# A change to a kernel

A Trainium2 kernel in raw Bass. Each change is traced through the code before it is run; then its result is given, and at the end why.

## The inputs

The reference program's inputs, by name, type and shape:

~~~text
x: float32 [3125, 128]
src: int32 [50000]
dst: int32 [50000]
edge_attr_128: float32 [50000, 128]
edge_type_6: int32 [50000]
node_type_3: int32 [3125]
L0_gnn_Wk: float32 [2, 3, 128, 128]
L0_gnn_Wq: float32 [2, 3, 128, 128]
L0_gnn_Wv: float32 [2, 3, 128, 128]
L0_gnn_Wa: float32 [2, 3, 128, 128]
L0_gnn_W_att: float32 [2, 4, 6, 32, 32]
L0_gnn_W_msg: float32 [2, 4, 6, 32, 32]
L0_gnn_pri: float32 [2, 4, 6]
L0_gnn_skip: float32 [2, 3]
L0_gnn_ln_g: float32 [2, 128]
L0_gnn_ln_b: float32 [2, 128]
L0_gnn_agg_w: float32 [2]
L0_gnn_agg_g: float32 [128]
L0_gnn_agg_b: float32 [128]
L1_gnn_Wq: float32 [128, 128]
L1_gnn_bq: float32 [128]
L1_gnn_Wk: float32 [128, 128]
L1_gnn_bk: float32 [128]
L1_gnn_Wv: float32 [128, 128]
L1_gnn_bv: float32 [128]
L1_gnn_Wo: float32 [128, 128]
L1_gnn_bo: float32 [128]
L1_gnn_Wc: float32 [128, 8]
L1_gnn_bc: float32 [8]
L1_gnn_W1: float32 [128, 512]
L1_gnn_b1: float32 [512]
L1_gnn_W2: float32 [512, 128]
L1_gnn_b2: float32 [128]
L1_gnn_g1: float32 [128]
L1_gnn_be1: float32 [128]
L1_gnn_g2: float32 [128]
L1_gnn_be2: float32 [128]
~~~

## The kernel

This version passes the check below. Parts that the changes do not touch are left out, as marked.

~~~python
import math
from contextlib import ExitStack
import numpy as np
import concourse.bass as bass
from concourse import mybir
from concourse.alu_op_type import AluOpType as ALU
F32 = mybir.dt.float32
BF16 = mybir.dt.bfloat16
I32 = mybir.dt.int32
ACT = mybir.ActivationFunctionType
X = mybir.AxisListType.X
P = 128
D = 128
# ... lines 14 to 16 left out
CH = 7
# ... lines 18 to 23 left out
STEPS = TILES + BLOCKS - 1
TAIL = -(-STEPS // CH) - CHUNKS
LAG = -(-(CH + BLOCKS - 1) // CH) - 1
GROUP = 5
GROUPS = BLOCKS // GROUP
QUAD = 4
QUADS = TILES // QUAD
QUAD_LAG = -(-(QUAD + BLOCKS - 1) // QUAD) - 1
BANKS = QUAD_LAG + 1
QUAD_LAPS = QUADS // BANKS
QUAD_TAIL = STEPS // QUAD - QUADS
# ... lines 35 to 40 stand in the diff
EPS = 1e-5
HID = 4 * D
ROWS = ["ln_g0", "ln_g1", "ln_b0", "ln_b1", "agg_g", "agg_b", "bq", "bk", "bv", "bo", "b2", "g1", "be1", "g2", "be2"]
SCAN_LEN = 2 * CH
SCANS = TILES // SCAN_LEN
SCAN_ROWS = SCANS * HEADS0
# ... lines 47 to 50 left out
ROW = 2 * D + HEADS0
# ... lines 52 to 54 left out
class Group:
    def __init__(self, block, first, end, whole):
        self.block, self.first, self.end, self.whole = block, first, end, whole
        self.lo = max(0, int(edges_below(first, -1) // P))
        self.hi = REAL - 1 if end >= NODES else min(REAL - 1, int(edges_below(end, 1) // P))
        self.tiles = self.hi - self.lo + 1
        self.rows = self.tiles * HEADS0
# ... lines 62 to 78 left out
GROUPS_OF = make_groups()
# ... lines 80 to 86 left out
        tiles = range(q * QUAD, min(q * QUAD + QUAD, REAL))
# ... lines 88 to 100 left out
def wait(eng, sem, count):
    if not isinstance(count, int) or count > 0:
        eng.wait_ge(sem, count)
# ... lines 104 to 127 left out
def path_words(nc, eng, table, c, steps, per=CH):
# ... lines 129 to 154 left out
        self.base, self.n, self.per = self.start + i * per, 0, per
# ... lines 156 to 167 left out
    def sb(self, name, shape, dt=F32):
        return self.stack.enter_context(self.nc.sbuf_tensor(f"{self.name}_{name}", shape, dt))
    def ps(self, name, shape, dt=F32):
        return self.stack.enter_context(self.nc.psum_tensor(f"{self.name}_{name}", shape, dt))
    def sem(self, name):
        self.sems.append(self.nc.alloc_semaphore(f"{self.name}_{name}"))
        return self.sems[-1]
    def block(self):
        return self.nc.Block()
def load_inputs(nc, g):
    with Phase(nc, "load") as p:
# ... lines 179 to 198 left out
        with p.block() as block:
# ... lines 200 to 204 left out
            def _(act):
# ... lines 206 to 210 left out
                nc.scalar.activation(skipe[:], skip[:], ACT.Exp, scale=-1.0).then_inc(expd, 1)
                act.wait_ge(made, 2)
                nc.scalar.activation(small[:, 4:6], small[:, 2:4], ACT.Exp, accum_out=small[:, 6:7]).then_inc(expd, 1)
# ... lines 214 to 289 left out
def count_keys(nc, g, groups, before, name):
    G = groups
# ... lines 292 to 333 left out
def count_blocks(nc, g, starts, name):
    G, CT = BLOCKS, 2 * CH
    pairs = TILES // (2 * CT)
    with Phase(nc, name) as p:
# ... lines 338 to 340 left out
        sums = p.ps("sums", [P, 512])
# ... lines 342 to 369 left out
def place_keys(nc, g, groups, before, name, records_to=None, positions=None, edge_attributes=False):
    G = groups
    CT = 2 * CH if 2 * CH * G <= 512 else CH
    pairs = TILES // (2 * CT)
    with Phase(nc, name) as p:
# ... lines 375 to 385 left out
        chain, turn = p.sem("chain"), p.sem("turn")
# ... lines 387 to 395 left out
        with p.block() as block:
# ... lines 397 to 435 left out
            if edge_attributes:
# ... lines 437 to 446 left out
                def _(act):
                    with act.Fori(0, pairs) as i:
                        for h in range(2):
                            act.wait_ge(rows_out[h], i * 32)
                            for k in range(pieces):
                                act.wait_ge(ea_used[h][k // 2], i * 2 + k % 2 + 1)
                                nc.scalar.activation(edge_row[:, h, k * piece:(k + 1) * piece], edge_sums[k][0:HEADS1, 0:piece],
                                                     ACT.Identity, bias=g.bc[:]).then_inc(ea_kept[h], 1)
                            act.wait_ge(ea_kept[h], i * pieces + pieces)
                            for q in range(2):
                                act.dma_start(g.edge_rows[q, bass.ds(i * 2 + h, 1)].rearrange("c h l -> (c h) l"),
                                              edge_row[q * HEADS0:(q + 1) * HEADS0, h, :]).then_inc(rows_out[h], 16)
                    for h in range(2):
                        act.wait_ge(rows_out[h], pairs * 32)
            if records_to is not None:
                @block.scalar
                def _(act):
                    with act.Fori(0, pairs) as i:
                        for h in range(2):
                            act.wait_ge(scattered[h], i * (16 * CT))
                            act.sem_inc(turn, 1)
                            nc.scalar.copy(rec[:, h], g.rec[:, bass.ds((i * 2 + h) * CT, CT), :]).then_inc(copied[h], 1)
# ... lines 469 to 489 left out
def path_table(nc, g, starts, table, name):
    with Phase(nc, name) as p:
        made, counted = p.sem("made"), p.sem("counted")
        B, S = BLOCKS, STEPS
# ... lines 494 to 501 left out
        small, node, tiles = p.ps("small", [P, 512]), p.ps("node", [P, 512]), p.ps("tiles", [P, 512])
# ... lines 503 to 650 left out
def typed_tables(nc, g, layer, x, name, keys_at=0):
    with Phase(nc, name) as p:
        xm = p.sb("xm", [P, TYPES, D])
        xt = p.sb("xt", [P, TYPES, D])
        kvq = p.sb("kvq", [P, 3, D])
        tab = p.sb("tab", [P, RELS, 2, D])
        pt, pk, pvq = p.ps("pt", [P, 512]), p.ps("pk", [P, 512]), p.ps("pvq", [P, 512])
        pr = [p.ps(f"pr{j}", [P, 512]) for j in range(4)]
        masked, turned, xt_ready, projected = p.sem("masked"), p.sem("turned"), p.sem("xt_ready"), p.sem("projected")
        kvq_ready, related, tab_ready = p.sem("kvq_ready"), p.sem("related"), p.sem("tab_ready")
        tab_out, chain = p.sem("tab_out"), p.sem("chain")
        rest = p.sb("rest", [P, 1, D])
        half = RELS - 4
        with p.block() as block:
            @block.vector
            def _(dve):
                v, ch = nc.vector, Chain(dve, chain)
                def mask(b):
# ... lines 669 to 687 left out
            def _(pe):
# ... lines 689 to 695 left out
                def project(b):
# ... lines 697 to 753 left out
def local_targets(nc, g, name):
    T = TILES // 4
    with Phase(nc, name) as p:
        rows = p.sb("rows", [1, 2, STEPS])
# ... lines 758 to 761 left out
        tile_b, node_b, turned, picked, count = (p.ps(n, [P, 512]) for n in ("tile_b", "node_b", "turned", "picked", "count"))
# ... lines 763 to 794 left out
def turn_edge_scores(nc, g, name, to_columns):
    J, G, R, L = SCAN_LEN, 7, SCAN_ROWS, SCAN_LEN * P
    JG = J // G
    with Phase(nc, name) as p:
        rows = p.sb("rows", [R, L])
        columns = p.sb("columns", [P, J, SCANS, HEADS0])
        bank = [p.ps(f"bank{j}", [P, 512]) for j in range(G)]
# ... lines 802 to 804 left out
        with p.block() as block:
            @block.sync
            def _(sp):
                for q in range(2):
# ... lines 809 to 811 left out
                    else:
                        sp.wait_ge(made, (q + 1) * (1 + G))
                        sp.dma_start(in_dram[q], rows[:]).then_inc(moved, 16)
# ... lines 815 to 844 left out
def sort_edge_scores(nc, g):
    copy_over(nc, g.by_edge.rearrange("(t p) w -> p t w", p=P), g.edge_sc[:], "by_edge_out")
    with Phase(nc, "by_edge_in") as p:
        idx, rows = p.sb("idx", [P, 2, CH], I32), p.sb("rows", [P, 2, CH, HEADS1])
        indexed, turn = p.sem("indexed"), p.sem("turn")
        gathered, kept = [p.sem(f"gathered{h}") for h in range(2)], [p.sem(f"kept{h}") for h in range(2)]
        with p.block() as block:
            @block.scalar
            def _(act):
                with act.Fori(0, PAIRS) as i:
                    for h in range(2):
                        act.wait_ge(gathered[h], i * (16 * CH))
                        act.sem_inc(turn, 1)
                        nc.scalar.copy(idx[:, h, :], g.number[:, bass.ds((i * 2 + h) * CH, CH)]).then_inc(indexed, 1)
# ... lines 859 to 870 left out
            def _(dve):
                with dve.Fori(0, PAIRS) as i:
                    for h in range(2):
                        dve.wait_ge(gathered[h], i * (16 * CH) + 16 * CH)
                        dve.sem_inc(turn, 1)
                        nc.vector.tensor_copy(g.edge_sc[:, bass.ds((i * 2 + h) * CH, CH), :], rows[:, h]).then_inc(kept[h], 1)
# ... lines 877 to 900 left out
        for k, (_, _, node, slot) in enumerate(words):
# ... lines 902 to 908 left out
def gather_scores(nc, g, heads, with_values, tab, idx, near, name):
    H = heads
    W = 2 * D if with_values else D
    with Phase(nc, name) as p:
# ... lines 913 to 922 left out
        per = 16 * QUAD
# ... lines 924 to 926 left out
        with p.block() as block:
            @block.scalar
            def _(act):
                def quad(i, j, parity):
                    n = i * BANKS + j
                    ones.keep(act, multiplied, n, parity).then_inc(ones.copied, 1)
                    if not in_tail(i):
                        wait(act, gathered[j], i * per)
                        act.sem_inc(turn, 1)
                        nc.scalar.copy(cur[:, j, :], idx[:, bass.ds(n * QUAD, QUAD)]).then_inc(indexed, 1)
# ... lines 937 to 1007 left out
def segment_bounds(nc, g, name):
    H, J, G, R = HEADS0, SCAN_LEN, 7, SCAN_ROWS
    JG, L = J // G, J * P
    with Phase(nc, name) as p:
        seg = p.sb("seg", [R, L])
        columns = p.sb("columns", [P, J, SCANS, H])
        bank = [p.ps(f"bank{j}", [P, 512]) for j in range(G)]
# ... lines 1015 to 1043 left out
def segment_softmax(nc, g, group, name, scale=None):
    H = HEADS0
    J = SCAN_LEN
    G = 7
    JG = J // G
    L = J * P
    R = SCAN_ROWS
    with Phase(nc, name) as p:
# ... lines 1052 to 1061 left out
        bank = [p.ps(f"bank{j}", [P, 512]) for j in range(G)]
# ... lines 1063 to 1070 left out
        with p.block() as block:
# ... lines 1072 to 1076 left out
            def _(dve):
                v, ch = nc.vector, Chain(dve, made)
                if scale is not None:
                    v.tensor_scalar(by_scan[:], heads, scale, None, ALU.mult).then_inc(dve_note, 1)
# ... lines 1081 to 1160 left out
            def _(act):
# ... lines 1162 to 1166 left out
                nc.scalar.activation(seg[:], a[:], ACT.Exp).then_inc(act_done, 1)
# ... lines 1168 to 1172 left out
def aggregate(nc, g, table, name, weighted):
    width = D if weighted else MSG
    with Phase(nc, name) as p:
# ... lines 1176 to 1180 left out
        sums = p.ps("sums", [P, 7 * 512])
        blocks_of_sums = sums[:, 0:BLOCKS * D].rearrange("p (b d) -> p b d", d=D)
        landed = [p.sem(f"landed{j}") for j in range(RING)]
        cleared, zeroed, ready, marked, stepped = (p.sem(n) for n in ("cleared", "zeroed", "ready", "marked", "stepped"))
# ... lines 1185 to 1191 left out
        with p.block() as block:
# ... lines 1193 to 1224 left out
            else:
                @block.gpsimd
                def _(pool):
                    def weigh(i, j, steps):
                        pool.wait_ge(landed[j], i * 16 + 16)
                        rows = ring[:, j].rearrange("p t (h d) -> p t h d", h=HEADS0)
                        w = g.score[:, bass.ds((i * RING + j) * CH, CH), 0:HEADS0]
                        nc.gpsimd.tensor_tensor(rows, rows, spread(w, 3, D // HEADS0), ALU.mult)\
                            .then_inc(ready, 1)
                    laps(pool, weigh, tail=False, peel=False)
            @block.vector
            def _(dve):
# ... lines 1237 to 1240 left out
                def mark(i, j, steps):
# ... lines 1242 to 1249 left out
                    for k, (_, slot, node, _) in enumerate(path_words(nc, dve, table, c, steps)):
                        if k < VECTOR_STEPS:
                            ins = v.tensor_scalar(oh[:, h, k, :], flat(blocks[:, bass.ds(node, 1), :]),
# ... lines 1253 to 1260 left out
                v.tensor_copy(g.agg[:], blocks_of_sums).then_inc(kept, 1)
                dve.wait_ge(kept, 1)
            @block.tensor
            def _(pe):
                pe.wait_ge(cleared, 1)
                for j in range(7):
                    nc.tensor.matmul(sums[:, j * 512:(j + 1) * 512], zeros[:, 0:P], zeros[:], start=True, stop=True).then_inc(zeroed, 1)
                def chunk(i, j, steps):
                    c, h = i * RING + j, j % slots_of_ones
                    pe.wait_ge(marked, c + 1)
                    if weighted and not in_tail(i):
                        pe.wait_ge(ready, c + 1)
                    pe.sem_inc(turn, 1)
                    for k, (_, slot, node, _) in enumerate(path_words(nc, pe, table, c, steps)):
                        mm = nc.tensor.matmul(flat(blocks_of_sums[:, bass.ds(node, 1), :]), oh[:, h, k, :],
                                              flat(slots[:, bass.ds(slot, 1), 0:D]), start=False, stop=True, skip_group_check=True)
                    mm.then_inc(stepped, 1)
                laps(pe, chunk)
def make_plan(tables):
# ... lines 1280 to 1286 stand in the diff
            put(u + d, stage, k)
        soften = u + 5
        w = max(u + 4, weigh)
        for i in range(len(grp.parts())):
            put(w + i, "weigh", k, i)
# ... lines 1292 to 1304 stand in the diff
    for _i in range(len(_g.parts())):
        PART_AT[_k, _i] = len(PART_AT)
PARTS_TO = [PART_AT[k, len(g.parts()) - 1] + 1 for k, g in enumerate(GROUPS_OF)]
QUAD_PARTS = [max(PART_AT[k, i] + 1 for k, g in enumerate(GROUPS_OF) for i, (q, _, _) in enumerate(g.parts()) if q == Q)
              for Q in range(QUADS)]
BLOCK_PARTS = [max(PARTS_TO[k] for k, g in enumerate(GROUPS_OF) if g.block == b) for b in range(BLOCKS)]
SPLIT = [k for k, g in enumerate(GROUPS_OF) if not g.whole]
OH_RING = 74
HOTS = 3
WAYS = 32 + HEADS0
def make_oh_ring():
    at, old, pos = [], [], 0
    held = []
    for q, (_, n) in enumerate(QUAD_STEPS):
# ... lines 1319 to 1327 left out
def check_plan(plan):
    slot = {s: u for u, stages in plan.items() for s in stages}
# ... lines 1330 to 1342 left out
        def sb(name, shape, dt=F32):
            return stack.enter_context(nc.sbuf_tensor(f"win_{name}", shape, dt))
        n = len(GROUPS_OF)
        self.near = sb("near", [P, NEAR], BF16)
        self.mask = sb("mask", [P, n, P + 1], BF16)
        self.all = sb("all", [WAYS, n, MOST], BF16)
        self.only = sb("only", [P, len(SPLIT), P], BF16)
# ... lines 1350 to 1352 left out
def prepare_windows(nc, g, w):
    BANKS_OF = 4
    with Phase(nc, "windows") as p:
        steps, base = p.sb("steps", [P, NEAR], I32), p.sb("base", [P, NEAR])
        before, after = p.sb("before", [P, TILES], I32), p.sb("after", [P, TILES], I32)
# ... lines 1358 to 1363 left out
        bank = [p.ps(f"bank{h}", [P, 512]) for h in range(BANKS_OF)]
# ... lines 1365 to 1371 left out
        def keep(copy, k, done):
# ... lines 1373 to 1376 left out
            copy(w.mask[0:R, k, P:P + 1], b[0:R, 2 * P - 1:2 * P]).then_inc(done, 1)
        with p.block() as block:
# ... lines 1379 to 1429 left out
            def _(pe):
# ... lines 1431 to 1435 left out
                for k, grp in enumerate(GROUPS_OF):
# ... lines 1437 to 1439 left out
                    for a in range(2):
                        mm = t_.transpose(b[0:R, a * P:(a + 1) * P], spreads[:, a, at].rearrange("p t h -> p (t h)"), g.ident[:])
                    if k in SPLIT:
                        mm = t_.transpose(b[0:R, 2 * P:3 * P], limits[:, SPLIT.index(k), 0:grp.tiles].rearrange("p t h -> p (t h)"),
                                          g.ident[:])
                    mm.then_inc(turned, 1)
def stream_layer(nc, g, w, layer, x, y, tab_in, tab_out):
    tables = tab_out is not None
    plan = make_plan(tables)
# ... lines 1449 to 1451 left out
    with Phase(nc, f"stream{layer}") as p:
# ... lines 1453 to 1456 left out
        score = p.sb("score", [P, TILES, HEADS0])
# ... lines 1458 to 1462 left out
        carry = p.sb("carry", [P, 2])
        car = p.sb("car", [WAYS, MOST + 1])
        den = p.sb("den", [P, 2, HEADS0])
        agg, aggt = p.sb("agg", [P, D]), p.sb("aggt", [P, D])
# ... lines 1467 to 1475 stand in the diff
        turned_oh = p.ps("turned_oh", [P, WIDEST * P], BF16)
        sums = [p.ps(f"sums{h}", [P, 512]) for h in range(2)]
        soft = p.ps("soft", [P, 512])
        node_a, node_b = p.ps("node_a", [P, 512]), p.ps("node_b", [P, 512])
# ... lines 1480 to 1482 left out
        turned_s, ended, picked, carried, returned, lowered, raised, turned_p, kept_p, weighed, heated, added = (
            p.sem(n) for n in ("turned_s", "ended", "picked", "carried", "returned", "lowered", "raised", "turned_p", "kept_p",
                               "weighed", "heated", "added"))
        divided, turned_a, kept_a, rested, mixed, updated, spread_out, rooted, normed = (
            p.sem(n) for n in ("divided", "turned_a", "kept_a", "rested", "mixed", "updated", "spread_out", "rooted", "normed"))
        masked, turned_x, kept_x, projected, kept_kvq, related, tab_ready, tab_sent = (
            p.sem(n) for n in ("masked", "turned_x", "kept_x", "projected", "kept_kvq", "related", "tab_ready", "tab_sent"))
        chain, ready, parted = p.sem("chain"), p.sem("ready"), p.sem("parted")
        tiles_of = lambda q: range(q * QUAD, min(q * QUAD + QUAD, REAL))
        filled = lambda q: (q // SLOTS) * 16 * QUAD + 16 * len(tiles_of(q))
        at_ring = lambda t: t % (SLOTS * QUAD)
        kept_to = [0]
        for grp in GROUPS_OF:
            kept_to.append(kept_to[-1] + len(ring_runs(grp)))
        with p.block() as block:
# ... lines 1498 to 1507 left out
            def _(pe):
# ... lines 1509 to 1525 left out
                def stage(name, k, i=0):
                    if name in ("scores", "ends", "back", "probs"):
                        grp = GROUPS_OF[k]
                        R, T = grp.rows, grp.tiles
                    if name == "scores":
                        pe.wait_ge(summed, grp.hi // QUAD + 1)
                        wait(pe, lowered, k)
                        wait(pe, kept_p, kept_to[k])
                        t_.transpose(soft[0:R, 0:P], score[:, grp.lo:grp.hi + 1, :].rearrange("p t h -> p (t h)"), g.ident[:])\
                            .then_inc(turned_s, 1)
                    elif name == "ends":
# ... lines 1537 to 1540 left out
                    elif name == "back":
# ... lines 1542 to 1546 left out
                    elif name == "probs":
                        pe.wait_ge(raised, k + 1)
                        t_.transpose(soft[:, 2 * P:2 * P + R], expo[0:R, :], g.ident[0:R, 0:R]).then_inc(turned_p, 1)
                    elif name == "sum":
                        q, t0, t1 = GROUPS_OF[k].parts()[i]
                        n, b = PART_AT[k, i], GROUPS_OF[k].block
# ... lines 1553 to 1559 stand in the diff
                            mm = t_.matmul(sums[b % 2][:, 0:D + HEADS0], hot[:, n % HOTS, t - t0, :], ring[:, at_ring(t), D:ROW],
                                           start=(first and t == GROUPS_OF[k].lo), stop=(final and t == GROUPS_OF[k].hi))
# ... lines 1562 to 1579 stand in the diff
                            for t in range(TYPES):
                                wt = g.typed(a, layer + 1, t)
# ... lines 1582 to 1599 stand in the diff
                turn(0)
                for q in range(QUADS + 1):
                    for j in range(4):
                        if q < QUADS and j < len(tiles_of(q)):
                            if j == 0:
# ... lines 1605 to 1613 left out
            def _(dve):
                v, ch = nc.vector, Chain(dve, chain)
# ... lines 1616 to 1630 left out
                def reduce(q):
                    n = len(tiles_of(q))
                    dve.wait_ge(scored, q + 1)
                    v.tensor_reduce(score[:, q * QUAD:q * QUAD + n, :],
                                    prod[:, q % 2, 0:n].rearrange("p t (h d) -> p t h d", h=HEADS0), X, ALU.add).then_inc(summed, 1)
# ... lines 1636 to 1641 left out
                def stage(name, k, i=0):
                    if name in ("scores", "ends", "back"):
                        grp = GROUPS_OF[k]
# ... lines 1645 to 1657 left out
                    elif name == "back":
                        dve.wait_ge(returned, k + 1)
                        for a, one in enumerate((tile_of, tile_of[:, ::-1])):
# ... lines 1661 to 1670 left out
                    elif name == "weigh":
                        q, t0, t1 = GROUPS_OF[k].parts()[i]
                        at = slice(at_ring(t0), at_ring(t0) + t1 - t0 + 1)
                        dve.wait_ge(kept_p, kept_to[k + 1])
                        rows = lambda a: ring[:, at, a * D:(a + 1) * D].rearrange("p t (h d) -> p t h d", h=HEADS0)
                        v.tensor_tensor(rows(1), rows(0), spread(ring[:, at, 2 * D:ROW], 3, D // HEADS0), ALU.mult).then_inc(weighed, 1)
                    elif name == "divide":
                        dve.wait_ge(added, BLOCK_PARTS[k])
                        ch(v.tensor_scalar(den[:, 0], sums[k % 2][:, D:D + HEADS0], 0.5, None, ALU.max))
                        ch(v.reciprocal(den[:, 1], den[:, 0]))
                        wait(dve, turned_a, k)
                        v.tensor_tensor(agg[:].rearrange("p (h d) -> p h d", h=HEADS0),
                                        sums[k % 2][:, 0:D].rearrange("p (h d) -> p h d", h=HEADS0),
                                        spread(den[:, 1], 2, D // HEADS0), ALU.mult).then_inc(divided, 1)
                    elif name == "update":
# ... lines 1686 to 1692 stand in the diff
                            else:
                                to.then_inc(updated, 1)
                                dve.wait_ge(updated, k + 1)
                        ch(v.bn_stats(parts[:], new[:]))
                        wait(dve, rooted, k)
                        v.bn_aggr(mv[:], parts[:]).then_inc(spread_out, 1)
                    elif name == "normalise":
                        dve.wait_ge(rooted, k + 1)
                        ch(v.reciprocal(std[:, 1:2], std[:, 0:1]))
                        ch(v.scalar_tensor_tensor(shifted_new[:], new[:], mv[:, 0:1], g.row(f"ln_g{layer}"), ALU.subtract, ALU.mult))
                        v.scalar_tensor_tensor(y[:, k, :], shifted_new[:], std[:, 1:2], g.row(f"ln_b{layer}"), ALU.mult, ALU.add)\
                            .then_inc(normed, 1)
                    elif name == "project":
                        dve.wait_ge(kept_kvq, k + 1)
                        part = lambda a: g.q_parts[:, k:k + 1, a, :]
                        q = kvq[:, 2:3, :]
                        ch(v.tensor_scalar(part(0), q, 1.0, None, ALU.mult))
                        ch(v.tensor_tensor(left[:], q, part(0), ALU.subtract))
                        ch(v.tensor_scalar(part(1), left[:], 1.0, None, ALU.mult))
                        v.tensor_tensor(part(2), left[:], part(1), ALU.subtract).then_inc(parted, 1)
                def side(u):
                    for s in plan.get(u, ()):
# ... lines 1715 to 1723 stand in the diff
                    side(4 * q)
                    if q:
                        multiply(q - 1)
                    side(4 * q + 1)
                    if q:
# ... lines 1729 to 1735 left out
                dve.wait_ge(normed, BLOCKS)
                if tables:
                    dve.wait_ge(parted, BLOCKS)
            @block.scalar
            def _(act):
                s = nc.scalar
                def keep_turned(q):
# ... lines 1743 to 1745 left out
                    s.copy(oht[:, q % 2, 0:n * P], turned_oh[:, 0:n * P]).then_inc(copied, 1)
                def stage(name, k, i=0):
                    if name == "back":
                        R = GROUPS_OF[k].rows
                        act.wait_ge(lowered, k + 1)
                        wait(act, turned_p, k)
                        s.activation(expo[0:R], fw[0:R], ACT.Exp).then_inc(raised, 1)
                    elif name == "probs":
# ... lines 1754 to 1756 left out
                        for t0, t1 in ring_runs(GROUPS_OF[k]):
                            c = 2 * P + (t0 - GROUPS_OF[k].lo) * HEADS0
                            n = t1 - t0 + 1
                            s.copy(ring[:, at_ring(t0):at_ring(t0) + n, 2 * D:ROW],
                                   soft[:, c:c + n * HEADS0].rearrange("p (t h) -> p t h", h=HEADS0)).then_inc(kept_p, 1)
                    elif name == "weigh":
# ... lines 1763 to 1765 left out
                        act.wait_ge(marked, q + 1)
                        wait(act, added, n - HOTS + 1)
                        s.copy(hot[:, n % HOTS, 0:t1 - t0 + 1, :], oh[:, first:first + t1 - t0 + 1, :]).then_inc(heated, 1)
                    elif name == "turn_sums":
                        wait(act, updated, k)
# ... lines 1771 to 1810 stand in the diff
                    side(4 * q)
                    if q + 1 < QUADS:
                        keep_turned(q + 1)
                    for j in range(1, 4):
# ... lines 1815 to 1817 left out
            if tables:
                @block.sync
                def _(sp):
                    for b in range(BLOCKS):
                        sp.wait_ge(tab_ready, 4 * b + 4)
                        sp.dma_start(tab_out.rearrange("(n r) w -> n (r w)", r=RELS)[b * P:(b + 1) * P, :],
                                     tab[:].rearrange("p r a d -> p (r a d)")).then_inc(tab_sent, 16)
                    sp.wait_ge(tab_sent, BLOCKS * 16)
def typed_update(nc, g, layer, x, y):
    with Phase(nc, f"upd{layer}") as p:
        xm = p.sb("xm", [P, TYPES, GROUP, D])
        xt = p.sb("xt", [P, GROUP, TYPES, D])
# ... lines 1830 to 1832 left out
        masked, turned, xt_ready, projected = p.sem("masked"), p.sem("turned"), p.sem("xt_ready"), p.sem("projected")
        chain, updated = p.sem("chain"), p.sem("updated")
        with p.block() as block:
            @block.vector
            def _(dve):
                v, ch = nc.vector, Chain(dve, chain)
                ch(v.tensor_scalar(keep[:], g.gate[:, layer, :], -1.0, 2.0, ALU.mult, ALU.add))
                def mask(n):
                    wait(dve, turned, n)
                    for t in range(TYPES):
                        v.tensor_tensor(xm[:, t], g.agg[:, bass.ds(n * GROUP, GROUP), :],
                                        spread(g.mask[:, t, bass.ds(n * GROUP, GROUP)], 2, D), ALU.mult).then_inc(masked, 1)
                def update(n):
                    at = bass.ds(n * GROUP, GROUP)
                    wait(dve, updated, n)
# ... lines 1848 to 1851 left out
                    v.tensor_tensor(y[:, at, :], gated[:], rest[:], ALU.add).then_inc(updated, 1)
# ... lines 1853 to 1860 left out
            def _(pe):
                t_ = nc.tensor
                def turn_rows(n):
                    wait(pe, xt_ready, n)
                    pe.wait_ge(masked, n * TYPES + TYPES)
# ... lines 1866 to 1869 left out
                def project(n):
                    wait(pe, updated, n)
# ... lines 1872 to 1882 left out
            def _(act):
                with act.Fori(0, GROUPS) as n:
                    act.wait_ge(projected, n)
                    act.wait_ge(turned, n + 1)
                    nc.scalar.copy(xt[:].rearrange("p b t d -> p (b t d)"), pt[:, 0:GROUP * TYPES * D]).then_inc(xt_ready, 1)
def plain_tables(nc, g, x):
    with Phase(nc, "tab2") as p:
        xs, xt = p.sb("xs", [P, GROUP, D]), p.sb("xt", [P, GROUP, D])
# ... lines 1891 to 1894 left out
        qkv_ready, out, chain = p.sem("qkv_ready"), p.sem("out"), p.sem("chain")
        bias = g.rows[:, ROWS.index("bq") * D:(ROWS.index("bq") + 3) * D]
        with p.block() as block:
# ... lines 1898 to 1919 left out
            def _(pe):
# ... lines 1921 to 1926 left out
                def project(n):
# ... lines 1928 to 1938 left out
            def _(act):
                with act.Fori(0, GROUPS) as n:
                    act.wait_ge(projected, n)
                    act.wait_ge(turned, n + 1)
                    nc.scalar.copy(flat(xt[:]), pt[:, 0:GROUP * D]).then_inc(xt_ready, 1)
# ... lines 1944 to 1950 left out
def scatter_messages(nc, g):
    with Phase(nc, "msg") as p:
# ... lines 1953 to 1959 left out
        per = 16 * QUAD
# ... lines 1961 to 1963 left out
        with p.block() as block:
# ... lines 1965 to 2005 left out
            def _(act):
                act.wait_ge(cleared, 2)
                def quad(i, j, parity):
# ... lines 2009 to 2015 left out
                    nc.scalar.copy(ring[:, slot, :, D], g.src[:, bass.ds(m * QUAD, QUAD)]).then_inc(named, 1)
                    nc.scalar.copy(idx[:, slot, :], g.pos[:, bass.ds(m * QUAD, QUAD)]).then_inc(named, 1)
# ... lines 2018 to 2032 left out
def output_projection(nc, g, x, y):
    with Phase(nc, "proj") as p:
        xs, xt = p.sb("xs", [P, GROUP, D]), p.sb("xt", [P, GROUP, D])
        pt, ph = p.ps("pt", [P, 1024]), p.ps("ph", [P, 1024])
        copied, turned, xt_ready, projected, updated = (p.sem(n) for n in ("copied", "turned", "xt_ready", "projected", "updated"))
        made = p.sem("made")
        with p.block() as block:
            @block.vector
            def _(dve):
                with dve.Fori(0, GROUPS) as n:
                    at = bass.ds(n * GROUP, GROUP)
                    dve.wait_ge(turned, n)
                    nc.vector.tensor_scalar(xs[:], g.agg[:, at, :], 1.0, None, ALU.mult).then_inc(copied, 1)
                    dve.wait_ge(projected, n + 1)
                    nc.vector.tensor_tensor(y[:, at, :], ph[:, 0:GROUP * D].rearrange("p (b d) -> p b d", d=D),
                                            x[:, at, :], ALU.add).then_inc(updated, 1)
                dve.wait_ge(updated, GROUPS)
# ... lines 2050 to 2052 left out
            def _(pe):
                with pe.Fori(0, GROUPS) as n:
# ... lines 2055 to 2059 left out
                    pe.wait_ge(updated, n)
# ... lines 2061 to 2065 left out
            def _(act):
                with act.Fori(0, GROUPS) as n:
                    act.wait_ge(projected, n)
                    act.wait_ge(turned, n + 1)
                    nc.scalar.copy(flat(xt[:]), pt[:, 0:GROUP * D]).then_inc(xt_ready, 1)
def feed_forward(nc, g, xn, x2, x1, y, out):
    with Phase(nc, "ffn") as p:
        xs, xt = p.sb("xs", [P, GROUP, D]), p.sb("xt", [P, GROUP, D])
        hid = p.sb("hid", [P, GROUP, 4, P])
        pt, p1 = p.ps("pt", [P, 1024]), p.ps("p1", [P, GROUP, 4, P])
        copied, turned, xt_ready, opened, hid_ready, closed, updated = (
            p.sem(n) for n in ("copied", "turned", "xt_ready", "opened", "hid_ready", "closed", "updated"))
        made, stored = p.sem("made"), p.sem("stored")
        width = GROUP * P
        with p.block() as block:
            @block.vector
            def _(dve):
# ... lines 2083 to 2086 left out
                def add(n):
                    dve.wait_ge(closed, n + 1)
                    nc.vector.tensor_tensor(y[:, bass.ds(n * GROUP, GROUP), :],
                                            pt[:, 0:width].rearrange("p (b d) -> p b d", d=D),
                                            x2[:, bass.ds(n * GROUP, GROUP), :], ALU.add).then_inc(updated, 1)
# ... lines 2092 to 2097 left out
            def _(pe):
                t_ = nc.tensor
                with pe.Fori(0, GROUPS) as n:
                    pe.wait_ge(updated, n)
# ... lines 2102 to 2118 left out
            def _(act):
                with act.Fori(0, GROUPS) as n:
                    act.wait_ge(opened, n * GROUP)
                    act.wait_ge(turned, n + 1)
                    nc.scalar.copy(flat(xt[:]), pt[:, 0:width]).then_inc(xt_ready, 1)
# ... lines 2124 to 2130 left out
            def _(sp):
                sp.wait_ge(updated, GROUPS)
                sp.dma_start(out, flat(y[:])).then_inc(stored, 16)
                sp.wait_ge(stored, 16)
class Graph:
    def __init__(self, nc, stack, ins):
        self.ins = ins
        def sb(name, shape, dt=F32):
            return stack.enter_context(nc.sbuf_tensor(name, shape, dt))
        self.ident, self.tri = sb("ident", [P, P]), sb("tri", [P, P])
# ... lines 2141 to 2151 left out
        self.rows = sb("rows", [P, len(ROWS) * D])
        self.mask, self.gate = sb("mask", [P, TYPES, BLOCKS]), sb("gate", [P, LAYERS, BLOCKS])
# ... lines 2154 to 2166 left out
        self.rel_tab, self.q_tab = dram("rel_tab", [NP * RELS, 2 * D]), dram("q_tab", [NP, D])
        self.next_tab = dram("next_tab", [NP * RELS, 2 * D])
        self.edge_rows = dram("edge_rows", [2, SCANS, HEADS0, SCAN_LEN * P])
# ... lines 2170 to 2172 left out
        def sb(name, shape, dt=F32):
            return stack.enter_context(nc.sbuf_tensor(name, shape, dt))
# ... lines 2175 to 2178 left out
    def sorted_buffers(self, nc, stack, name):
        def sb(n, shape, dt=F32):
            return stack.enter_context(nc.sbuf_tensor(f"{name}_{n}", shape, dt))
# ... lines 2182 to 2185 left out
        self.agg = sb("agg", [P, BLOCKS, D])
        self.score = sb("score", [P, TILES, HEADS1])
    def row(self, name):
        at = ROWS.index(name)
        return self.rows[:, at * D:(at + 1) * D]
    def typed3(self, which, layer):
        at = (which * LAYERS + layer) * TYPES
        return self.wtyped[:, at * D:(at + TYPES) * D]
# ... lines 2194 to 2199 stand in the diff
def path_phases(nc, g, name):
    digits(nc, g, 1, f"{name}_block", shift=7)
    with nc.sbuf_tensor(f"{name}_starts", [1, BLOCKS], F32) as starts:
        count_blocks(nc, g, starts[:], f"{name}_count")
        path_table(nc, g, starts[:], g.tab_dst, f"{name}_path")
    local_targets(nc, g, f"{name}_near")
    segment_bounds(nc, g, f"{name}_bounds")
def sort_records(nc, g):
    with nc.sbuf_tensor("before", [P, 1 + LO * TILES], F32) as before:
# ... lines 2209 to 2216 left out
def any_layers(nc, g):
    with ExitStack() as stack:
# ... lines 2219 to 2221 left out
        for l in range(LAYERS):
            typed_tables(nc, g, l, x, name=f"any_tab{l}")
            gather_scores(nc, g, HEADS0, True, g.rel_tab, g.rel_idx, g.q_parts, f"scores{l}")
            segment_softmax(nc, g, 0, f"softmax{l}")
            aggregate(nc, g, g.tab_dst, f"agg{l}", True)
# ... lines 2227 to 2237 left out
def build_program(nc, ins, out):
    with ExitStack() as stack:
        g = Graph(nc, stack, ins)
        if True:
            with nc.sbuf_tensor("dst_rows_sb", [P, TILES + 1], I32) as g.dst_rows, nc.sbuf_tensor("range", [P, 2, TILES], F32) as g.range:
# ... lines 2243 to 2248 left out
            with nc.If(unordered > 0):
                nc.all_engine_barrier()
                with nc.sbuf_tensor("any_keys", [P, TILES], F32) as g.keys:
# ... lines 2252 to 2261 left out
            with nc.sbuf_tensor("src_keys", [P, TILES], F32) as g.keys, nc.sbuf_tensor("before_blocks", [P, 1 + BLOCKS * TILES], F32) as before:
# ... lines 2263 to 2265 left out
                with nc.sbuf_tensor("tab_src_sb", [1, 4 * STEPS], I32) as tab:
# ... lines 2267 to 2269 left out
        with nc.If(unordered > 0):
            with nc.sbuf_tensor("edge_sc", [P, TILES, HEADS1], F32) as g.edge_sc:
# ... lines 2272 to 2278 left out
        with nc.sbuf_tensor("keys_again", [P, TILES], F32) as g.keys:
# ... lines 2280 to 2291 left out
        with nc.sbuf_tensor("v_parts", [P, BLOCKS, 3, D], BF16) as g.v_parts:
# ... lines 2293 to 2297 left out
        with nc.sbuf_tensor("tab_src_in", [1, 4 * STEPS], I32) as tab:
# ... lines 2299 to 2310 left out
    for a, at in enumerate((0, WAYS - h)):
# ... lines 2312 to 2325 left out
def lay_out(inp):
# ... lines 2327 to 2340 left out
    tiles = [t for t, _ in STEP_LIST]
# ... lines 2342 to 2353 left out
    for which, name in enumerate(("L0_gnn_W_att", "L0_gnn_W_msg")):
# ... lines 2355 to 2362 left out
    rows = dict(ln_g0=a["L0_gnn_ln_g"][0], ln_g1=a["L0_gnn_ln_g"][1], ln_b0=a["L0_gnn_ln_b"][0],
                ln_b1=a["L0_gnn_ln_b"][1], agg_g=a["L0_gnn_agg_g"], agg_b=a["L0_gnn_agg_b"])
    for n in ("bq", "bk", "bv", "bo", "b2", "g1", "be1", "g2", "be2"):
        rows[n] = a["L1_gnn_" + n]
# ... lines 2367 to 2382 left out
~~~

## The check

Each version is built for the chip and then run in the instruction-level simulator with its race detector on. The run must end, and the outputs must be finite and agree with the reference within bounds. A version can fail by a data race, a semaphore race, a deadlock, NaN or inf, wrong values, a read of memory that it has not written, or a refusal by the build. The simulator fills memory that was never written with NaN and refuses most reads of bytes that still belong to an earlier tile.

## Change 1, to the kernel above

~~~diff
--- before.py
+++ after.py
@@ -35,6 +35,7 @@
 REC = 4
 TYPES, RELS, LAYERS = 3, 6, 2
 HEADS0, HEADS1 = 4, 8
+DH0 = D // HEADS0
 MSG = 132
 LO, HI = 64, NP // 64
 BIG = 1.0e30
@@ -1280,7 +1281,7 @@
     at = {}
     def put(u, *stage):
         at.setdefault(u, []).append(stage)
-    soften = weigh = node = 0
+    soften = weigh = summing = tables_at = 0
     for k, grp in enumerate(GROUPS_OF):
         u = max(4 * (grp.hi // QUAD + 1) + 2, soften, weigh - 3)
         for d, stage in enumerate(("scores", "ends", "back", "probs")):
@@ -1292,13 +1293,15 @@
             put(w + i + 1, "sum", k, i)
         weigh = w + len(grp.parts())
         if k + 1 == len(GROUPS_OF) or GROUPS_OF[k + 1].block != grp.block:
-            n = max(weigh + 1, node)
-            stages = ["divide", "turn_sums", "update", "normalise"]
+            n = max(weigh + 1, summing)
+            for d, stage in enumerate(("divide", "turn_sums", "update", "normalise")):
+                put(n + d, stage, grp.block)
+            summing = n + 4
             if tables:
-                stages += ["turn_nodes", "project", "relate0", "relate1", "relate2"]
-            for d, stage in enumerate(stages):
-                put(n + d, stage, grp.block)
-            node = n + len(stages)
+                n = max(n + 4, tables_at)
+                for d, stage in enumerate(("turn_nodes", "project", "relate0", "relate1")):
+                    put(n + d, stage, grp.block)
+                tables_at = n + 4
     return at
 PART_AT = {}
 for _k, _g in enumerate(GROUPS_OF):
@@ -1467,9 +1470,9 @@
         keep, share = p.sb("keep", [P, BLOCKS]), p.sb("share", [P, TYPES, BLOCKS])
         rest, new, shifted_new = p.sb("rest", [P, D]), p.sb("new", [P, D]), p.sb("shifted_new", [P, D])
         parts, mv, std = p.sb("parts", [P, 6]), p.sb("mv", [P, 2]), p.sb("std", [P, 2])
-        eps = p.sb("eps", [P, 1])
+        eps, warm = p.sb("eps", [P, 1]), p.sb("warm", [P, 2])
         if tables:
-            xm, xt, kvq = p.sb("xm", [P, TYPES, D]), p.sb("xt", [P, TYPES, D]), p.sb("kvq", [P, 3, D])
+            picker, xt, kvq = p.sb("picker", [P, TYPES, P]), p.sb("xt", [P, TYPES, D]), p.sb("kvq", [P, 3, D])
             tab = p.sb("tab", [P, RELS, 2, D])
             left = p.sb("left", [P, 1, D])
         near_rows = [p.ps(f"near_rows{h}", [P, QUAD, P]) for h in range(2)]
@@ -1553,7 +1556,7 @@
                         first = k == 0 or GROUPS_OF[k - 1].block != b
                         final = k + 1 == K or GROUPS_OF[k + 1].block != b
                         if first and i == 0:
-                            wait(pe, divided, b - 1)
+                            wait(pe, updated, b - 1)
                         pe.wait_ge(weighed, n + 1)
                         pe.wait_ge(heated, n + 1)
                         for t in range(t0, t1 + 1):
@@ -1562,18 +1565,18 @@
                         mm.then_inc(added, 1)
                     elif name == "turn_sums":
                         pe.wait_ge(divided, k + 1)
-                        if tables:
-                            wait(pe, tab_ready, 4 * k)
-                        t_.transpose(node_a[:, 0:D], agg[:], g.ident[:]).then_inc(turned_a, 1)
+                        t_.transpose(sums[k % 2][:, 2 * D:3 * D], agg[:], g.ident[:]).then_inc(turned_a, 1)
                     elif name == "update":
                         pe.wait_ge(kept_a, k + 1)
-                        wait(pe, updated, k)
-                        t_.matmul(node_b[:, 0:TYPES * D], aggt[:], g.typed3(3, layer), start=True, stop=True).then_inc(mixed, 1)
+                        t_.matmul(sums[k % 2][:, 0:2 * D], aggt[:], g.typed3(3, layer)[:, 0:2 * D], start=True, stop=True)
+                        t_.matmul(sums[k % 2][:, 3 * D:4 * D], aggt[:], g.typed3(3, layer)[:, 2 * D:3 * D], start=True, stop=True)\
+                            .then_inc(mixed, 1)
                     elif name == "turn_nodes":
+                        pe.wait_ge(normed, k + 1)
                         pe.wait_ge(masked, TYPES * k + TYPES)
-                        for t in range(TYPES):
-                            mm = t_.transpose(node_a[:, t * D:(t + 1) * D], xm[:, t, :], g.ident[:])
-                        mm.then_inc(turned_x, 1)
+                        wait(pe, tab_ready, 4 * k)
+                        t_.matmul(node_a[:, 0:TYPES * D], y[:, k, :], picker[:].rearrange("p t n -> p (t n)"), start=True, stop=True)\
+                            .then_inc(turned_x, 1)
                     elif name == "project":
                         pe.wait_ge(kept_x, k + 1)
                         for a in range(3):
@@ -1582,18 +1585,16 @@
                                 lhs, rhs = (wt, xt[:, t, :]) if a < 2 else (xt[:, t, :], wt)
                                 mm = t_.matmul(node_b[:, a * D:(a + 1) * D], lhs, rhs, start=(t == 0), stop=(t == TYPES - 1))
                         mm.then_inc(projected, 1)
-                    elif name == "relate0":
+                    elif name in ("relate0", "relate1"):
+                        a = int(name == "relate1")
                         pe.wait_ge(kept_kvq, k + 1)
-                        t_.matmul(node_a[:, 0:4 * D], kvq[:, 0, :], g.relation(0, layer + 1)[:, 0:4 * D], start=True, stop=True)\
-                            .then_inc(related, 1)
-                    elif name == "relate1":
-                        t_.matmul(node_b[:, 0:2 * D], kvq[:, 0, :], g.relation(0, layer + 1)[:, 4 * D:6 * D], start=True, stop=True)
-                        t_.matmul(node_b[:, 2 * D:4 * D], kvq[:, 1, :], g.relation(1, layer + 1)[:, 0:2 * D], start=True, stop=True)\
-                            .then_inc(related, 1)
-                    elif name == "relate2":
-                        pe.wait_ge(tab_ready, 4 * k + 1)
-                        t_.matmul(node_a[:, 0:4 * D], kvq[:, 1, :], g.relation(1, layer + 1)[:, 2 * D:6 * D], start=True, stop=True)\
-                            .then_inc(related, 1)
+                        if a:
+                            pe.wait_ge(tab_ready, 4 * k + 2)
+                        for h in range(HEADS0):
+                            rows = slice(h * DH0, (h + 1) * DH0)
+                            mm = t_.matmul((node_a, node_b)[h % 2][:, h // 2 * RELS * DH0:(h // 2 + 1) * RELS * DH0], kvq[rows, a, :],
+                                           g.head_relations(a, layer + 1, h), start=True, stop=True)
+                        mm.then_inc(related, 1)
                 def side(u):
                     for s in plan.get(u, ()):
                         stage(*s)
@@ -1686,7 +1687,8 @@
                         dve.wait_ge(mixed, k + 1)
                         dve.wait_ge(rested, k + 1)
                         for t in range(TYPES):
-                            to = v.scalar_tensor_tensor(new[:], node_b[:, t * D:(t + 1) * D], share[:, t, k:k + 1],
+                            at = (0, D, 3 * D)[t]
+                            to = v.scalar_tensor_tensor(new[:], sums[k % 2][:, at:at + D], share[:, t, k:k + 1],
                                                         rest[:] if t == 0 else new[:], ALU.mult, ALU.add)
                             if t < TYPES - 1:
                                 ch(to)
@@ -1715,9 +1717,10 @@
                         stage(*s)
                 v.memset(car[:, 0:1], -BIG).then_inc(ready, 1)
                 v.memset(eps[:], EPS).then_inc(ready, 1)
+                v.memset(warm[:], 0.0).then_inc(ready, 1)
                 ch(v.tensor_scalar(keep[:], g.gate[:, layer, :], -1.0, 2.0, ALU.mult, ALU.add))
                 ch(v.tensor_tensor(share[:], g.mask[:], spread(g.gate[:, layer, :], 1, TYPES), ALU.mult))
-                dve.wait_ge(ready, 2)
+                dve.wait_ge(ready, 3)
                 mark(0)
                 mark(1)
                 for q in range(QUADS + 1):
@@ -1771,40 +1774,37 @@
                         s.activation(rest[:], x[:, k, :], ACT.Identity, scale=keep[:, k:k + 1]).then_inc(rested, 1)
                         act.wait_ge(turned_a, k + 1)
                         wait(act, mixed, k)
-                        s.copy(aggt[:], node_a[:, 0:D]).then_inc(kept_a, 1)
+                        s.copy(aggt[:], sums[k % 2][:, 2 * D:3 * D]).then_inc(kept_a, 1)
+                        if tables:
+                            wait(act, turned_x, k)
+                            for t in range(TYPES):
+                                s.activation(picker[:, t, :], g.ident[:], ACT.Identity, scale=g.mask[:, t, k:k + 1]).then_inc(masked, 1)
                     elif name == "update":
                         act.wait_ge(spread_out, k + 1)
                         wait(act, normed, k)
                         s.activation(std[:, 0:1], mv[:, 1:2], ACT.Sqrt, bias=eps[:]).then_inc(rooted, 1)
-                    elif name == "normalise" and tables:
-                        act.wait_ge(normed, k + 1)
-                        wait(act, turned_x, k)
-                        for t in range(TYPES):
-                            s.activation(xm[:, t, :], y[:, k, :], ACT.Identity, scale=g.mask[:, t, k:k + 1]).then_inc(masked, 1)
+                        s.activation(warm[:, 1:2], warm[:, 0:1], ACT.Exp)
                     elif name == "turn_nodes":
                         act.wait_ge(turned_x, k + 1)
                         wait(act, projected, k)
                         s.copy(xt[:].rearrange("p t d -> p (t d)"), node_a[:, 0:TYPES * D]).then_inc(kept_x, 1)
                     elif name == "project":
                         act.wait_ge(projected, k + 1)
-                        wait(act, related, 3 * k)
+                        wait(act, related, 2 * k)
                         wait(act, parted, k)
                         s.copy(kvq[:].rearrange("p a d -> p (a d)"), node_b[:, 0:3 * D]).then_inc(kept_kvq, 1)
-                    elif name == "relate0":
-                        act.wait_ge(related, 3 * k + 1)
-                        wait(act, tab_sent, 16 * k)
-                        s.copy(tab[:, 0:4, 1, :], node_a[:].rearrange("p (r d) -> p r d", d=D)).then_inc(tab_ready, 1)
-                    elif name == "relate1":
-                        act.wait_ge(related, 3 * k + 2)
-                        s.copy(tab[:, 4:6, 1, :], node_b[:, 0:2 * D].rearrange("p (r d) -> p r d", d=D)).then_inc(tab_ready, 1)
-                        s.copy(tab[:, 0:2, 0, :], node_b[:, 2 * D:4 * D].rearrange("p (r d) -> p r d", d=D)).then_inc(tab_ready, 1)
-                    elif name == "relate2":
-                        act.wait_ge(related, 3 * k + 3)
-                        s.copy(tab[:, 2:6, 0, :], node_a[:].rearrange("p (r d) -> p r d", d=D)).then_inc(tab_ready, 1)
+                    elif name in ("relate0", "relate1"):
+                        a = int(name == "relate1")
+                        act.wait_ge(related, 2 * k + a + 1)
+                        if not a:
+                            wait(act, tab_sent, 16 * k)
+                        for j, bank in enumerate((node_a, node_b)):
+                            s.copy(tab[:, :, 1 - a, :].rearrange("p r (i j d) -> p j i r d", j=2, d=DH0)[:, j],
+                                   bank[:, 0:2 * RELS * DH0].rearrange("p (i r d) -> p i r d", i=2, d=DH0)).then_inc(tab_ready, 1)
                 def side(u):
                     for a in plan.get(u, ()):
                         stage(*a)
-                act.wait_ge(ready, 2)
+                act.wait_ge(ready, 3)
                 act.wait_ge(chain, 2)
                 keep_turned(0)
                 for q in range(QUADS + 1):
@@ -2194,6 +2194,9 @@
     def typed(self, which, layer, t):
         at = (which * LAYERS + layer) * TYPES + t
         return self.wtyped[:, at * D:(at + 1) * D]
+    def head_relations(self, which, layer, h):
+        rows = slice(h * DH0, (h + 1) * DH0)
+        return self.relation(which, layer).rearrange("p (r d) -> p r d", d=D)[rows, :, rows]
     def relation(self, which, layer):
         at = (2 * layer + which) * RELS
         return self.wrel[:, at * D:(at + RELS) * D]
~~~

### Trace

1. The diff, in order.
- `DH0 = D // HEADS0` = 32.
- `make_plan`: the node chain splits into four sum stages (`summing`) and four table stages (`tables_at`). `relate2` goes.
- SBUF: `warm` [P, 2] is added and `xm` becomes `picker` [P, 3, P], the same size.
- PE `sum`: the wait moves from `divided` to `updated`. `turn_sums` and `update` move from `node_a`/`node_b` to `sums[k % 2]`.
- `turn_nodes`: one matmul of `y` with `picker`. The relates become four 32-row matmuls each.
- DVE: `update` reads columns 0, D and 3D of `sums`; `warm` is memset and `ready` goes to 3.
- ACT: `picker` is built in `turn_sums`, a `warm` Exp is added, and the relate copies are regrouped.
- `head_relations` is new.

2. Plan arithmetic. `soften = u + 5`, and `u >= weigh - 3` gives u+4 > weigh, so w = u+4 and n = u+5+parts unless `summing` binds. `summing` keeps n at least 4 apart from block to block. By induction, the table start T_k = max(n_k+4, T_(k-1)+4) = n_k+4. For n_0 = 20, divide to normalise take slots 20 to 23 and the tables take 24 to 27. The next block starts at 24 or later, with tables from 28 or later. Table stages of successive blocks never overlap.

3. Can PE's `sum` of block b stand ahead of `update` of b-2 in program order and hang? `wait(pe, updated, b - 1)` needs update(b-2), at slot n_(b-2)+2. Group starts are at least 5 apart, so the first sum of block b is at u_(b-2)+15 or later. The update is at u_(b-2)+7+parts where `summing` does not bind. A larger parts moves the later groups back too, since `u >= weigh - 3`. Blocks 0 and 1 wait for nothing, since `wait` drops counts of 0 or less. No cycle is visible; the checks in `check_plan` are left out.

4. The `sums` bank (512 fp32). Accumulation uses columns 0 to 131. `divide` reads them, then `divided`. PE `turn_sums` waits `divided >= k+1` and writes 256 to 383. ACT copies these and increments `kept_a`. PE `update` waits `kept_a >= k+1` and writes 0 to 255 and 384 to 511. DVE waits `mixed` and reads 0, 128 and 384, matching types 0, 1 and 2. For block 2, sum waits `updated >= 1`, which is block 0's last read; `updated` rises once per block. That covers both data and bank: during block k+1's sums, readers of block k use the other bank. The second `start=True` clears written bits, not data, as the Trainium skill's PSUM page says, and nothing later adds to those columns before a new start.

5. `aggt` and `agg`: ACT still waits `mixed >= k` before rewriting `aggt`, and DVE waits `turned_a >= k` before rewriting `agg`. The removed PE wait on `updated` protected `node_b`, which `update` no longer writes.

6. `picker`. ACT builds `ident * mask` per type, three increments of `masked`. PE waits `masked >= 3k+3`, `normed >= k+1` and `tab_ready >= 4k`. `lhsT = y[:, k, :]` is [nodes, D], so the result is y transposed times diag(mask), equal to the three old masked transposes; N = 384 fits a bank. Rewriting waits `turned_x >= k`. That increment comes at slot n_(k-1)+4 and the ACT stage is at n_k+1 >= n_(k-1)+5, so it is earlier in the plan. For k=0 the wait vanishes. `y` comes from DVE `normalise`, ordered by `normed`.

7. Relates. Relate0 writes both node banks. `node_a` was last read by the `xt` copy, before `kept_x`, which PE's project awaited; `node_b` by the `kvq` copy, before `kept_kvq`. Relate1 waits `tab_ready >= 4k+2`, the two relate0 copies. Relate1 copies give 4k+4, which the DMA and the next `turn_nodes` (4(k+1)) expect. `related` is 2 per block, used as 2k+a+1 and 2k. The previous DMA out of `tab` is covered by `tab_sent >= 16k` before relate0's copies.

8. Indices. h = 2i+j goes to bank j, columns 192i to 192i+191, ordered (r, d). The destination `(i j d)` is column 64i+32j+d, which is 32h+d. Key goes to slot 1 and value to slot 0, as before. Using only rows and columns of one head needs block-diagonal relations; the fill in `lay_out` is left out. Per-head attention and message weights with `HEADS0` fit that, though the printed lines do not prove it.

9. Operand legality. `kvq[rows]` starts at partitions 0, 32, 64 and 96, and the relation operand starts at the same ones, which are legal row tiles. The moving operand is [32, 6, 32] against a 2-D output of 192 columns; the element counts agree. Whether the builder demands equal rank is not printed.

10. Do h=0 and h=2 collide? They are different row tiles writing one bank, and neither waits for the other; h=1 goes to the other bank between them. The Trainium skill's PSUM page says that two TensorE writes from different row tiles into one bank and quadrant raise a collision on silicon when they overlap. Both start on PE in order, and disjoint columns do not excuse a bank conflict. This stays an open hazard on the chip; whether the race detector models overlap within one engine cannot be read from the code.

11. `warm`. DVE writes both columns and ACT waits `ready >= 3` before reading column 0. Column 1 is written once per block by ACT and read by nobody; exp(0) = 1 is finite. Successive writes are ordered by a chain: ACT waits `spread_out`, which DVE raises after waiting `rested`, an ACT increment issued after the previous `warm` write. At the end without tables, DVE awaits `normed`, which depends on `rooted`, issued before `warm`, so the last write is covered only by the end of the block. The printed code often adds closing waits, and whether the block's end drains engines is left out. This is the second open place. `Phase` reuses the bytes only after that end.

12. Weighing. The counts, banks, plan slots and index maps all close. Two items remain possible and neither is certain: row tiles sharing a node bank, and the last unawaited `warm` write. The riskiest new access in the traced lifetimes is the reuse of `sums[b % 2]`, closed by `wait(pe, updated, b - 1)`. The forecast is a pass, with a race as the main alternative and a build refusal after it.

Verdict before the run: it passes the check (chance of passing: 68 in 100).

### Result

The version failed with a data race.

~~~text
PsumBankConflict: PSUM bank conflict (core 0): PE WRITE(stream0_node_a) and the earlier PE WRITE(stream0_node_a) both use PSUM bank 6, partitions 0-31, and nothing orders them: the earlier instruction is PE instruction #1061 and engine PE is only synchronized with PE instructions through #1056. PSUM collision: two Tensor Engine matmuls from different row tiles (stationary operands at SBUF partitions 0 and 64, tiling mode 32x128) write the same PSUM bank quadrant (partitions 0-127 and 0-127) without ordering. The PE array runs different row tiles of one tiling mode concurrently; on trn2 this is NRT error 1004 (PSUM_COLLISION) at 4 or more fp32 columns per matmul and silently wrong sums at 1-2 columns.
Prior Instruction I-26404 :  PE Matmult wait:S[stream0_kept_kvq]>=1 out=[dt.float32@stream0_node_a_set:[[512, 128], [1, 192]]] in=[dt.float32@layer_weights_set+4608:[[6144, 32], [128, 6], [1, 32]], dt.float32@stream0_kvq_set:[[384, 32], [1, 128]]] start_tensor_calc=True stop_tensor_calc=True tile_size=(32, 128) tile_position=(0, 0) 
Current Instruction I-26406 :  PE Matmult out=[dt.float32@stream0_node_a_set+192:[[512, 128], [1, 192]]] in=[dt.float32@layer_weights_set+397888:[[6144, 32], [128, 6], [1, 32]], dt.float32@stream0_kvq_set+24576:[[384, 32], [1, 128]]] start_tensor_calc=True stop_tensor_calc=True tile_size=(32, 128) tile_position=(64, 0) 
~~~

## Trying a fix

Step 10 found this fault. I-26404 is `h=0` at row 0, I-26406 `h=2` at row 64; both write `node_a`, bank 6. PE is synchronized only through #1056, not #1061. `h=1` and `h=3` repeat it in `node_b`. Each bank's second write must wait for its first's completion.

~~~diff
--- before.py
+++ after.py
@@ -1592,8 +1592,9 @@
                             pe.wait_ge(tab_ready, 4 * k + 2)
                         for h in range(HEADS0):
+                            if h == 2:
+                                pe.wait_ge(related, 8 * k + 4 * a + 2)
                             rows = slice(h * DH0, (h + 1) * DH0)
-                            mm = t_.matmul((node_a, node_b)[h % 2][:, h // 2 * RELS * DH0:(h // 2 + 1) * RELS * DH0], kvq[rows, a, :],
-                                           g.head_relations(a, layer + 1, h), start=True, stop=True)
-                        mm.then_inc(related, 1)
+                            t_.matmul((node_a, node_b)[h % 2][:, h // 2 * RELS * DH0:(h // 2 + 1) * RELS * DH0], kvq[rows, a, :],
+                                      g.head_relations(a, layer + 1, h), start=True, stop=True).then_inc(related, 1)
                 def side(u):
                     for s in plan.get(u, ()):
@@ -1791,10 +1792,10 @@
                     elif name == "project":
                         act.wait_ge(projected, k + 1)
-                        wait(act, related, 2 * k)
+                        wait(act, related, 8 * k)
                         wait(act, parted, k)
                         s.copy(kvq[:].rearrange("p a d -> p (a d)"), node_b[:, 0:3 * D]).then_inc(kept_kvq, 1)
                     elif name in ("relate0", "relate1"):
                         a = int(name == "relate1")
-                        act.wait_ge(related, 2 * k + a + 1)
+                        act.wait_ge(related, 8 * k + 4 * a + 4)
                         if not a:
                             wait(act, tab_sent, 16 * k)
~~~

The wait before `h=2` counts the completions of `h=0` and `h=1`, so both banks are free of the earlier row tile; only matmuls in different banks can overlap. `related` now rises eight times per block, and both ACT thresholds follow. The uncounted increments come after the waits in order, so no semaphore race is expected. The main remaining risks are a hidden fault later in the tables and relation weights that are not block-diagonal. Chance of passing: 85 in 100.

The patched version passed the check.

The pass confirms that a completion wait between the two pairs closes the bank conflict in both node banks; the patched version was not run on a chip. It cures the fault. It gives up the overlap of heads 0 and 1 with heads 2 and 3, while the two heads of a pair, in different banks, may still overlap. Head 2 waits for head 1 as well, which only head 3 needs.

## Why change 1 failed

PE queue order does not keep different row tiles of one tiling mode off one bank and quadrant, as the Trainium skill's PSUM page says, and disjoint columns do not help. The old relates used all 128 rows of `kvq`, one row tile, so no such pair could arise. The fault is real on a chip: for colliding writes of 192 fp32 columns per matmul the page gives error 1004. No run on a chip is shown.

The trace in hindsight. Step 10 found the exact pair and cited the rule, then left it as "an open hazard" because "whether the race detector models overlap within one engine cannot be read from the code". The check counts a PSUM bank conflict as a fault, and the rule makes an unordered pair one. The printed loop has no wait between head 0 and head 2, which settles it. Step 10 did not add that heads 1 and 3 repeat the pattern in `node_b`.

Step 12 was wrong to say that the banks "all close". It called this item "possible" and listed it with the `warm` write, though the pair stands unordered in every block. It named the `sums` reuse as the riskiest access instead.

Step 11's doubt about the last `warm` Exp applies to the patched version as well, which keeps that line. So does step 9's doubt about rank. The check passed with both.

To carry over. When a full-height matmul is split into matmuls on slices of the contraction that fall in different row tiles, such as the 32-partition slices here, list each one's row tile, PSUM bank and output quadrants. For any two of one tiling mode with different row tiles and a common bank and quadrant, the second must be ordered after the first's completion, by a wait on it, a chain of waits or an explicit drain, even on one engine and with disjoint columns.
